# A change to a kernel

A Trainium2 kernel in raw Bass. Each change is traced through the code before it is run; then its result is given, and at the end why.

## The inputs

From the reference program:

~~~python
kernel_name = 'mk_gnn_preln_d4_gnn_r16_031f81'
~~~

The reference program's inputs, by name, type and shape:

~~~text
x: float32 [6250, 128]
src: int32 [100000]
dst: int32 [100000]
edge_attr_128: float32 [100000, 128]
L0_gnn_w1: float32 [128, 128]
L0_gnn_b1: float32 [128]
L0_gnn_w2: float32 [128, 128]
L0_gnn_b2: float32 [128]
L1_gnn_Wq: float32 [128, 128]
L1_gnn_bq: float32 [128]
L1_gnn_Wk: float32 [128, 128]
L1_gnn_bk: float32 [128]
L1_gnn_Wv: float32 [128, 128]
L1_gnn_bv: float32 [128]
L1_gnn_We: float32 [128, 128]
L1_gnn_Wskip: float32 [128, 128]
L1_gnn_bskip: float32 [128]
L1_gnn_Wbeta: float32 [384, 1]
L1_gnn_ln_gamma: float32 [128]
L1_gnn_ln_beta: float32 [128]
L2_gnn_W_neigh1: float32 [128, 128]
L2_gnn_b_neigh1: float32 [128]
L2_gnn_W_self1: float32 [128, 128]
L2_gnn_b_self1: float32 [128]
L2_gnn_W_neigh2: float32 [128, 128]
L2_gnn_b_neigh2: float32 [128]
L2_gnn_W_self2: float32 [128, 128]
L2_gnn_b_self2: float32 [128]
L3_gnn_W_src: float32 [128, 128]
L3_gnn_b_src: float32 [128]
L3_gnn_W_dst: float32 [128, 128]
L3_gnn_b_dst: float32 [128]
L3_gnn_W_edge: float32 [256, 128]
L3_gnn_b_edge: float32 [128]
L3_gnn_W_gate: float32 [384, 3]
L3_gnn_b_gate: float32 [3]
~~~

## The kernel

This version passes the check below. Parts that the changes do not touch are left out, as marked.

~~~python
import numpy as np
import concourse.bass as bass
from concourse import mybir
from contextlib import ExitStack, contextmanager
P = 128
NODES, EDGES, D = 6250, 100000, 128
HEADS = 8
HEAD_DIM = D // HEADS
BLOCKS = -(-NODES // P)
TAIL = NODES - (BLOCKS - 1) * P
TILES = -(-EDGES // P)
STEPS_MAX = TILES + BLOCKS - 1
U = 4
PARTS = 4
TURN = PARTS * U
TURNS = -(-STEPS_MAX // TURN)
STEPS = TURNS * TURN
# ... lines 18 to 24 left out
COLS = TILE_PAD
# ... lines 26 to 29 left out
BATCH = 4
BATCHES = TILE_PARTS // BATCH
assert BATCHES * BATCH == TILE_PARTS
BATCH_TILES = BATCH * U
BATCH_PAIRS = BATCH_TILES // 2
LATER = 512.0
SPLIT = 3 * D
HALF_BLOCKS = (BLOCKS - BLOCKS // 2, BLOCKS // 2)
assert VBLOCKS % 2 == 0
ZERO_GROUP = 4
# ... lines 40 to 47 stand in the diff
GROUP = 7
GROUPS = BLOCKS // GROUP
assert GROUPS * GROUP == BLOCKS
# ... lines 51 to 53 left out
ATT_W = D + HEADS
GATE_W = D + 4
RUNS = P // HEADS
# ... lines 57 to 76 left out
def wait(engine, sem, value):
    if not (isinstance(value, int) and value <= 0):
        engine.wait_ge(sem, value)
def edge_loop(engine, stages, turns=TURNS):
# ... lines 81 to 99 left out
class Chain:
    def __init__(self, engine, sem):
        self.engine, self.sem, self.count, self.turn = engine, sem, 0, None
    def after(self, instruction):
        instruction.then_inc(self.sem, 1)
        self.count += 1
        self.engine.wait_ge(self.sem, self.count if self.turn is None else self.turn + self.count)
    @contextmanager
    def loop(self, turns, per_turn):
        base = self.count
        with self.engine.Fori(0, turns) as i:
            self.turn = i * per_turn
            yield i
            assert self.count - base == per_turn, (self.count - base, per_turn)
        self.turn = None
        self.count = base + turns * per_turn
def program(nc, a, out):
    F32, I32, BF16 = mybir.dt.float32, mybir.dt.int32, mybir.dt.bfloat16
    ALU, ACT, AX = mybir.AluOpType, mybir.ActivationFunctionType, mybir.AxisListType
    PE, DVE, SP, ACTIVATION = (mybir.EngineType.PE, mybir.EngineType.DVE, mybir.EngineType.SP,
                               mybir.EngineType.Activation)
    ds = bass.ds
    with ExitStack() as ctx:
# ... lines 123 to 128 left out
        def part(buffer, at, shape, dtype=F32):
            size = int(np.prod(shape)) * (2 if dtype == BF16 else 4) // 4
            v = buffer[:, at:at + size]
            if dtype != F32:
                v = v.bitcast(dtype)
            if len(shape) > 1:
                names = "abc"[:len(shape)]
                v = v.rearrange(f"p ({' '.join(names)}) -> p {' '.join(names)}", **dict(zip(names[1:], shape[1:])))
            return v
# ... lines 138 to 154 left out
        stat = sb("stat", [P, 8, BLOCKS])
# ... lines 156 to 163 left out
        address = sb("address", [P, COLS], I32)
# ... lines 165 to 176 left out
        w_skip_beta, b_skip_beta = sb("w_skip_beta", [P, 1]), sb("b_skip_beta", [P, 1])
# ... lines 178 to 185 left out
        rows_flat, hot_flat, attr_t_flat, edge_flat, hot_t_flat, value_flat = (
# ... lines 187 to 196 left out
        small_flat = small[:].rearrange("p a b -> p (a b)")
# ... lines 198 to 209 left out
        stage_o = part(edge_flat, 0, (GROUP, D))
# ... lines 211 to 231 left out
        before = sb("before", [P, CHUNKS], I32)
# ... lines 233 to 243 left out
        other = part(acc_flat, weigh_at + 4 * P, (COLS,), I32)
        is_later = part(acc_flat, weigh_at + 4 * P + COLS, (2, BATCH_TILES), I32)
# ... lines 246 to 253 stand in the diff
        v_begun = part(t_flat, COLS + VBLOCKS, (PAIR_CHUNKS, VBLOCKS))
        tri = part(hot_t_flat, 2 * TILE_CHUNKS * BLOCKS, (P,))
# ... lines 256 to 282 left out
        def sem(name):
            if name not in sems:
                sems[name] = ctx.enter_context(nc.semaphore(name))
            return sems[name]
# ... lines 287 to 294 left out
        def bias(name, n=BLOCKS):
            return biases[:, BIASES.index(name), :].unsqueeze(1).broadcast_to((P, n, D))
        def weight(name):
            return weights_once[:, WEIGHTS_ONCE.index(name), :] if name in WEIGHTS_ONCE else weights[:, WEIGHTS.index(name), :]
        def registers(engine_type, row, at, count, top):
            _, values = nc.values_load_multi_w_load_instructions(
                row[0:1, ds(at, count)], engines=[engine_type], min_val=0, max_val=top,
# ... lines 302 to 305 left out
        def gathers(pool, k, table, width, sources, free):
            for n in range(GATHER_TURNS[k] * PARTS):
                r = n % PARTS
                if n >= PARTS:
                    free(n - PARTS)
                for u in range(U):
# ... lines 312 to 319 stand in the diff
                nc.vector.tensor_tensor(hot[:, r * U:(r + 1) * U, :], iota[:].unsqueeze(1).broadcast_to((P, U, P)),
                                        rel_col[:, ds((i * PARTS + r) * U, U)].unsqueeze(2).broadcast_to((P, U, P)),
                                        ALU.is_equal).then_inc(sem("hot_ready"), 1)
            return step
        class Sums:
            def __init__(self, order, hot0, width, first, ring, into=(acc_flat,)):
# ... lines 326 to 329 left out
                self.done0 = order * STEPS
# ... lines 331 to 346 left out
                    pe.sem_inc(sem("turn"), 1)
# ... lines 348 to 369 left out
            def end(self, dve):
                dve.wait_ge(sem("win_added"), self.added0 + TURN + STEPS)
# ... lines 372 to 381 left out
        def zero_sp(sp):
            def fill(g):
                for v in range(g * ZERO_GROUP, (g + 1) * ZERO_GROUP):
                    sp.dma_start(adj[v].rearrange("p (k f) -> p k f", f=GROUP * P),
                                 zeros.unsqueeze(1).broadcast_to((P, GROUPS, GROUP * P))).then_inc(zero_in[g % 2], 16)
# ... lines 387 to 393 left out
        def scatter_pool(pool, first, last):
            for n in range(first * BATCH, last * BATCH):
# ... lines 396 to 398 left out
                if n >= PARTS:
                    pool.wait_ge(adj_out[r], 16 * U * (n // PARTS))
                    pool.sem_inc(sem("parts_landed"), 1)
# ... lines 402 to 410 stand in the diff
                pool.wait_ge(adj_out[r], 16 * tiles)
                pool.sem_inc(sem("parts_landed"), 1)
        def pairs_dve(dve, chain):
            chain.after(nc.vector.tensor_tensor(tri, iota[:], step_no[:, 0:1].broadcast_to((P, P)), ALU.is_ge))
# ... lines 415 to 417 left out
            chain.after(nc.vector.tensor_tensor(weigh[:, 0, 0:P], iota[:], step_no[:, 0:1].broadcast_to((P, P)), ALU.is_lt))
# ... lines 419 to 441 left out
            nc.vector.tensor_tensor(v_begun, v_tops.unsqueeze(1).broadcast_to((P, PAIR_CHUNKS, VBLOCKS)),
                                    pair_small[:, 5, :].unsqueeze(2).broadcast_to((P, PAIR_CHUNKS, VBLOCKS)), ALU.is_ge).then_inc(sem("asked"), 1)
# ... lines 444 to 500 left out
        def same_dve(dve, chain, first, last):
# ... lines 502 to 507 left out
                dve.sem_inc(sem("turn"), 1)
                nc.vector.tensor_tensor(address[:, tiles], address[:, tiles], is_later[:, half, :], ALU.bitwise_xor).then_inc(sem("targets_ready"), 1)
            def batch(m, half):
                dve.wait_ge(key_in[half], (m - half) * 8 + 16)
                for k in range(BATCH_TILES):
                    at = ds(m * BATCH_TILES + k, 1)
                    ins = nc.vector.scalar_tensor_tensor(same[:, k, :], key_rows[:, half, k // 2, :], key_col[:, at], weigh[:, k % 2, :],
# ... lines 515 to 537 left out
                act.sem_inc(sem("turn"), 1)
# ... lines 539 to 565 left out
        def node_ends_pe(pe):
# ... lines 567 to 570 left out
            for b in range(BLOCKS):
# ... lines 572 to 574 left out
                ins = nc.tensor.transpose(banks(k % 2)[:, b % U * P:(b % U + 1) * P], bcast_col(node_v[:, 2, b:b + 1]), ident[:])
# ... lines 576 to 584 left out
        def v_steps_dve(dve, chain):
            def col(k):
                return v_small[:, k:k + 1]
            number = step_no[:, 0:1]
# ... lines 589 to 718 left out
                act.sem_inc(sem("turn"), 1)
# ... lines 720 to 728 left out
                dve.sem_inc(sem("turn"), 1)
                nc.vector.tensor_tensor(one(y, v), one(y, v), banks(s)[:, D:2 * D], ALU.add).then_inc(sem("y_middle"), 1)
                dve.wait_ge(sem("y_middle"), j * VBLOCKS + v + 1)
                dve.sem_inc(sem("turn"), 1)
# ... lines 733 to 767 left out
        def group(v, g):
            return v[:, ds(g * GROUP, GROUP), :]
# ... lines 770 to 797 left out
                dve.sem_inc(sem("g_used"), 1)
# ... lines 799 to 804 left out
                products.outputs[1][2](g, products.output(dve, g, 1)).then_inc(sem("g_used"), 1)
# ... lines 806 to 808 left out
        class Products:
# ... lines 810 to 815 left out
            def number(self, g, o):
                return g * len(self.outputs) + o
# ... lines 818 to 823 left out
            def act(self, act, ahead=lambda g: None):
                ahead(0)
                ahead(1)
                for g in range(GROUPS):
                    self.copy(act, g)
                    if g + 2 < GROUPS:
                        ahead(g + 2)
            def pe(self, pe, sums=0):
                def turn(g):
                    pe.wait_ge(sem(self.event), g + 1)
                    wait(pe, sem("g_t_copied"), self.src0 + g)
                    for j in range(GROUP):
                        last = nc.tensor.transpose(banks(0, 2)[:, j * P:(j + 1) * P], self.source[:, g * GROUP + j, :], ident[:])
                    last.then_inc(sem("g_t"), 1)
                def multiply(g):
                    pe.wait_ge(sem("g_t_copied"), self.src0 + (g + 1 if self.event is not None else 0))
                    for o, (matrix, columns, _) in enumerate(self.outputs):
                        wait(pe, sem("g_used"), self.out0 + max(self.number(g, o) - OUT_SETS + 1, 0))
                        pe.sem_inc(sem("turn"), 1)
                        for j in range(GROUP):
                            last = nc.tensor.matmul(self.place(g, o)[:, j, 0:columns], self.turned(g)[:, j, :], matrix, start=True, stop=True)
                        last.then_inc(sem("g_out"), 1)
                if self.event is None:
                    for g in range(GROUPS):
                        multiply(g)
                    return
                turn(0)
                for g in range(GROUPS):
                    if g + 1 < GROUPS:
                        turn(g + 1)
                    if g == 0:
                        wait(pe, sem("sum_added"), sums)
                    multiply(g)
            def output(self, engine, g, o):
                engine.wait_ge(sem("g_out"), self.out0 + self.number(g, o) + 1)
                engine.sem_inc(sem("turn"), 1)
                return self.place(g, o)[:, :, 0:self.outputs[o][1]]
            def outputs_dve(self, dve, g):
                for o, (_, _, take) in enumerate(self.outputs):
                    take(g, self.output(dve, g, o)).then_inc(sem("g_used"), 1)
            def dve(self, dve, ahead=lambda g: None, behind=lambda g: None):
                for g in range(GROUPS):
                    ahead(g)
                    self.outputs_dve(dve, g)
                    behind(g)
        def with_bias(target, name):
            return lambda g, src: nc.vector.tensor_tensor(group(target, g), src, bias(name, GROUP), ALU.add)
# ... lines 871 to 879 left out
        def take_queries(g, src):
            return nc.vector.scalar_tensor_tensor(group(t, g), src, 1.0 / HEAD_DIM ** 0.5, bias("L1_bq", GROUP), ALU.mult, ALU.add)
        def take_logits(g, src):
            wide = b_logit[:].unsqueeze(1).broadcast_to((P, GROUP, 8))
            nc.vector.tensor_tensor(group(logits_src, g), src[:, :, 0:4], wide[:, :, 0:4], ALU.add)
            return nc.vector.tensor_tensor(group(logits_dst, g), src[:, :, 4:8], wide[:, :, 4:8], ALU.add)
        def take_skip(g, src):
            return nc.vector.tensor_scalar(stat[:, 6, ds(g * GROUP, GROUP)], src[:, :, 0], b_skip_beta[:], None, ALU.add)
# ... lines 888 to 895 stand in the diff
                                            (weight("L3_Wedge_src"), D, lambda g, src: nc.vector.tensor_copy(group(h, g), src))],
                          turned=lambda g: group(t, g))
        p_gate_dst = Products(None, h, [(weight("L3_Wedge_dst"), D, with_bias(w, "L3_b_edge")), (weight("L3_Wdst"), D, with_bias(t, "L3_b_dst"))],
                              turned=lambda g: group(t, g))
        def root_act(act, m):
            act.wait_ge(sem("var_ready"), m + 1)
            nc.scalar.activation(stat[:, 4, :], stat[:, 3, :], ACT.Sqrt).then_inc(sem("root_ready"), 1)
        def rsqrt_dve(dve, chain, m, result):
            dve.wait_ge(sem("root_ready"), m + 1)
            chain.after(nc.vector.reciprocal(stat[:, 5, :], stat[:, 4, :]))
            chain.after(nc.vector.tensor_tensor(stat[:, 6, :], stat[:, 5, :], stat[:, 5, :], ALU.mult))
# ... lines 907 to 916 left out
        def norm_end(dve, chain, norm, m, halves=halves):
# ... lines 918 to 923 left out
            nc.vector.scalar_tensor_tensor(stat[:, 3, :], stat[:, 0, :], 0.25, stat[:, 2, :], ALU.mult, ALU.add).then_inc(sem("var_ready"), 1)
            chain.after(nc.vector.tensor_tensor(stat[:, 1, :], mean_even, mean_odd, ALU.add))
            rsqrt_dve(dve, chain, m, stat[:, 7, :])
            nc.vector.scalar_tensor_tensor(stat[:, 2, :], stat[:, 1, :], -0.5, stat[:, 7, :], ALU.mult, ALU.mult).then_inc(sem("norm_ready"), 1)
        def norm_rows(norm, source, function, event):
            def rows_of(act, g, target):
                for j in range(GROUP):
                    b = g * GROUP + j
                    last = nc.scalar.activation(target[:, ds(b, 1), :].rearrange("p b f -> p (b f)"),
                                                source[:, ds(b, 1), :].rearrange("p b f -> p (b f)"), function,
                                                bias=stat[:, 2, ds(b, 1)], scale=stat[:, 7, ds(b, 1)])
# ... lines 935 to 972 left out
        def att_load(sp, n, r):
            row0 = registers(SP, row0_row, n * U, U, (TILES - 1) * P)
            wait(sp, sem("att_turned"), n - PARTS + 1)
            for u in range(U):
                sp.dma_start(attr[:, r * U + u, :], a["attr"][ds(row0[u], P), :]).then_inc(attr_in[r], 16)
# ... lines 978 to 981 left out
        def value_load(sp, m, turn, r):
            wait(sp, sem("win_done"), (m - PARTS + 1) * U)
            sp.sem_inc(sem("turn"), 1)
            sp.wait_ge(value_out[r % RING2], turn * 32 + (16 * (r // RING2) + 16))
            sp.sem_inc(sem("turn"), 1)
            sp.dma_start(msg_att[:, r * U:(r + 1) * U, 0:D], d_value[:, ds(m * U, U), :]).then_inc(value_in[r], 16)
        def value_store(sp, n, r):
            sp.wait_ge(sem("kv_done"), n + 1)
            sp.dma_start(d_value[:, ds(n * U, U), :], value[:, r % RING2 * U:(r % RING2 + 1) * U, :]).then_inc(value_out[r % RING2], 16)
        def att_sp(sp, k):
            def step(i, r):
# ... lines 993 to 999 left out
                if summed_in_loop(k, m):
                    if isinstance(m, int) and m == 0:
                        sp.wait_ge(sem("h_moved"), 16)
                        sp.wait_ge(sem("x_added"), GROUPS)
# ... lines 1004 to 1038 left out
        def weighed(engine, of, turn, r):
            engine.wait_ge(sem("exp_ready"), FIRST_PIECE[of + 1])
            engine.wait_ge(value_in[r], 16 * (turn + FIRST_PART[of] // PARTS + 1))
            engine.sem_inc(sem("turn"), 1)
            at = msg_att[:, r * U:(r + 1) * U, 0:D].rearrange("p u (h d) -> p u h d", h=HEADS)
            return at, part_weights(of, turn, r).unsqueeze(3).broadcast_to((P, U, HEADS, HEAD_DIM))
# ... lines 1045 to 1051 stand in the diff
            for n in range(ALL_PARTS):
                r = n % PARTS
                if n >= PARTS:
                    pool.wait_ge(sem("kv_done"), n - PARTS + 1)
# ... lines 1056 to 1063 stand in the diff
            for m in range(TAIL_PART, ALL_PARTS):
                k = stretch_of(m)
                pool.wait_ge(sem("exp_ready"), FIRST_PIECE[k + 1])
                tail_values_arrived(pool, m)
                at = tail_message(m)[:, :, 0:D].rearrange("p u (h d) -> p u h d", h=HEADS)
                wide = part_weights(k, (m - FIRST_PART[k]) // PARTS, m % PARTS).unsqueeze(3).broadcast_to((P, U, HEADS, HEAD_DIM))
                pool.tensor_tensor(at, at, wide, ALU.mult).then_inc(sem("msg_ready"), 1)
        def weights_act(act, m, of, turn, r):
            wait(act, sem("win_done"), (m - PARTS + 1) * U)
            act.sem_inc(sem("turn"), 1)
            nc.scalar.activation(msg_att[:, r * U:(r + 1) * U, D:ATT_W], part_weights(of, turn, r), ACT.Copy).then_inc(sem("msg_weights"), 1)
        def hot_act(act, m, r, nth):
# ... lines 1076 to 1079 left out
            act.sem_inc(sem("turn"), 1)
            rows_r = hot_sum[:, r * U:(r + 1) * U, :]
            nc.scalar.activation(rows_r, rows_r, ACT.Relu, bias=1.0, scale=-1.0).then_inc(sem("hot_by_act"), 1)
        def load_resets(act, k, first, last):
            runs = d_reset[FIRST_PART[k] * U:FIRST_PART[k + 1] * U, :].rearrange("(j q) e -> j (q e)", j=RUNS)
            for j in range(first, last):
                act.dma_start(resets_all[j * HEADS:(j + 1) * HEADS, 0:RUN_PARTS[k] * U * P], runs[j, :].partition_broadcast(HEADS)).then_inc(sem("resets_in"), 16)
        RESETS_FROM, RESETS_AT_ONCE = 3, 2
        def att_act(act, k):
            def copy(n, r):
                act.wait_ge(sem("att_turned"), n + 1)
                wait(act, sem("eq_done"), n - RING2 + 1)
                nc.scalar.activation(attr_t[:, r % RING2], banks(0), ACT.Copy).then_inc(sem("att_copied"), 1)
                nc.scalar.activation(hot_t[:, r % RING2], banks(1), ACT.Copy).then_inc(sem("att_copied"), 1)
            def step(i, r):
                copy(part_of(k, i, r, 0)[0], r)
                m, of, turn, rm = part_of(k, i, r, WEIGHT_BACK)
                if summed_in_loop(k, m):
                    if isinstance(m, int) and m == 0:
                        act.wait_ge(sem("h_moved"), 16)
                        act.wait_ge(sem("x_added"), GROUPS)
# ... lines 1101 to 1126 left out
        def tail_act(act):
            act.wait_ge(sem("exp_ready"), FIRST_PIECE[STRETCHES])
            for m in range(TAIL_PART, ALL_PARTS):
# ... lines 1130 to 1133 left out
                if m % 2:
# ... lines 1135 to 1139 left out
                    nc.scalar.activation(rows_m, rows_m, ACT.Relu, bias=1.0, scale=-1.0).then_inc(sem("hot_by_act"), 1)
        def att_pe(pe, k):
# ... lines 1142 to 1154 left out
                pe.sem_inc(sem("turn"), 1)
# ... lines 1156 to 1162 left out
            def sums(m, r):
# ... lines 1164 to 1167 left out
                pe.sem_inc(sem("turn"), 1)
# ... lines 1169 to 1200 left out
                pe.sem_inc(sem("turn"), 1)
# ... lines 1202 to 1209 left out
        def att_dve(dve, chain, k):
# ... lines 1211 to 1220 left out
            def score_part(n, of, turn, r, m):
# ... lines 1222 to 1226 left out
                sums = summed_in_loop(k, m)
# ... lines 1228 to 1242 left out
                dve.sem_inc(sem("turn"), 1)
# ... lines 1244 to 1293 left out
            last.then_inc(sem("turned"), 1)
# ... lines 1295 to 1300 left out
                last.then_inc(sem("turned"), 1)
# ... lines 1302 to 1316 left out
        def max_dve(dve, chain, k):
# ... lines 1318 to 1328 left out
            dve.wait_ge(sem("turned"), turned_before(k) + 1)
# ... lines 1330 to 1377 left out
            for g in range(RUN_PARTS[k]):
                dve.wait_ge(sem("turned"), turned_before(k) + 2 + g)
                at = scores[k % 2][:, g * U * P:(g + 1) * U * P]
                nc.vector.tensor_tensor(at, at, banks(4 + g), ALU.subtract).then_inc(sem("turn_used"), 1)
            if k:
                dve.wait_ge(sem("rescale_wide"), k)
                nc.vector.tensor_copy(rescale, banks(4)[:, 0:ATT_W]).then_inc(sem("turn_used"), 1)
                dve.wait_ge(sem("turn_used"), USED[k + 1])
        def rescale_dve(dve, chain, k):
            block, = registers(DVE, block_row, FIRST_PART[k] * U, 1, BLOCKS - 1)
            nodes = att_acc[:, ds(block, 1), :].rearrange("p b f -> p (b f)")
            dve.wait_ge(sem("win_added"), TURN + FIRST_PART[k] * U)
            chain.after(nc.vector.tensor_tensor(rescale, nodes, rescale, ALU.mult))
            chain.after(nc.vector.tensor_tensor(nodes, nodes, rescale, ALU.add))
        def beta_act(act):
            act.wait_ge(sem("beta_dve"), 1)
# ... lines 1394 to 1424 stand in the diff
            dve.sem_inc(sem("beta_dve"), 1)
            with chain.loop(GROUPS, 1) as g:
                dve.wait_ge(sem("mix_scaled"), g + 1)
                dve.sem_inc(sem("turn"), 1)
# ... lines 1429 to 1451 stand in the diff
                at = target[:, ds(b, 1), :].rearrange("p b f -> p (b f)")
                last = nc.scalar.activation(at, at, ACT.Copy, scale=factor(b))
            last.then_inc(sem(event), 1)
        def mix_act(act):
            act.wait_ge(sem("beta_dve"), 2)
            with act.Fori(0, GROUPS) as g:
                act.wait_ge(sem("mix_out"), g + 1)
                act.sem_inc(sem("turn"), 1)
                scale_nodes(act, g, t, lambda b: stat[:, 2, ds(b, 1)], "mix_scaled")
# ... lines 1461 to 1464 left out
        def gate_pool(pool):
            for g in (GROUPS - 2, GROUPS - 1):
                pool.wait_ge(*gate_stored(g))
            pool.wait_ge(sem("g_out"), p_gate.out0 + p_gate.number(GROUPS, 0))
            gathers(pool, GATE_PASS, tab_gate, GATE_ROW, src_col, lambda n: pool.wait_ge(sem("gate_msg"), n + 1))
        def gate_act(act):
# ... lines 1471 to 1473 left out
            def copy(i, r):
                n = i * PARTS + r
                act.wait_ge(sem("gate_turned"), n + 1)
                wait(act, sem("gate_logits"), n - RING2 + 1)
# ... lines 1478 to 1489 left out
        def gate_pe(pe):
            def turn(i, r):
                n = i * PARTS + r
                pe.wait_ge(sem("hot_ready"), GATE_HOT0 + n + 1)
                wait(pe, sem("gate_copied"), n)
# ... lines 1495 to 1497 left out
            def logits(i, r):
# ... lines 1499 to 1501 left out
                wait(pe, sem("gate_in"), n - RING2 + 1)
                pe.sem_inc(sem("turn"), 1)
# ... lines 1504 to 1509 left out
            sums = gate_sums.step_pe(pe, lambda r, u: msg_gate[:, r * U + u, :], arrived)
            edge_loop(pe, [(1, logits), (3, sums), (0, turn)])
        def gate_dve(dve, chain):
            def logits(i, r):
# ... lines 1514 to 1519 left out
                nc.vector.tensor_reduce(gate_max[r % RING2], z[:, :, 0:3], AX.X, ALU.max).then_inc(sem("gate_step"), 1)
                dve.wait_ge(sem("gate_step"), 4 * n + 2)
                nc.vector.tensor_tensor(z, z, gate_max[r % RING2].unsqueeze(2).broadcast_to((P, U, 4)),
                                        ALU.subtract).then_inc(sem("gate_in"), 1)
            def gates(i, r):
                n, e = i * PARTS + r, gate_exp[r % RING2]
                dve.wait_ge(sem("gate_exp"), n + 1)
                nc.vector.tensor_reduce(gate_sum[r % RING2], e[:, :, 0:3], AX.X, ALU.add).then_inc(sem("gate_step"), 1)
                dve.wait_ge(sem("gate_step"), 4 * n + 3)
                nc.vector.reciprocal(gate_max[r % RING2], gate_sum[r % RING2]).then_inc(sem("gate_step"), 1)
                dve.wait_ge(sem("gate_step"), 4 * n + 4)
                nc.vector.tensor_tensor(msg_gate[:, r * U:(r + 1) * U, D:D + 3], e[:, :, 0:3],
                                        gate_max[r % RING2].unsqueeze(2).broadcast_to((P, U, 3)), ALU.mult).then_inc(sem("gates_ready"), 1)
# ... lines 1533 to 1550 left out
            sums, sums2 = by_block(acc_flat, BLOCKS, GATE_W), by_block(h_flat, BLOCKS, GATE_W)
# ... lines 1552 to 1555 left out
                dve.sem_inc(sem("turn"), 1)
# ... lines 1557 to 1559 left out
                dve.sem_inc(sem("turn"), 1)
                nc.vector.tensor_tensor(group(x, g), at, group(w, g), ALU.add).then_inc(sem("out_ready"), 1)
        def gate_end_act(act):
            sums = by_block(acc_flat, BLOCKS, GATE_W)
            with act.Fori(0, GROUPS) as g:
                act.wait_ge(sem("gates_summed"), g + 1)
                act.sem_inc(sem("turn"), 1)
                scale_nodes(act, g, t, lambda b: sums[:, ds(b, 1), GATE1:GATE1 + 1].rearrange("p b f -> p (b f)"), "gate1_part")
        def gate_end_pool(pool):
            sums = by_block(acc_flat, BLOCKS, GATE_W)
            with pool.Fori(0, GROUPS) as g:
                pool.wait_ge(sem("gates_summed"), g + 1)
                pool.sem_inc(sem("turn"), 1)
# ... lines 1573 to 1575 left out
                pool.sem_inc(sem("turn"), 1)
# ... lines 1577 to 1579 left out
        def derived_pe(pe):
            pe.wait_ge(sem("weights_in"), 16 * 7)
            pe.wait_ge(sem("bias_wide"), 1)
            def product(at, n, pairs):
                for k, (left, right) in enumerate(pairs):
                    ins = nc.tensor.matmul(derived[:, at:at + n], left, right, start=k == 0, stop=k == len(pairs) - 1)
# ... lines 1586 to 1593 left out
        def derived_dve(dve, chain):
            dve.wait_ge(sem("weights_in"), 16 * 7)
            nc.vector.tensor_copy(bias_wide, bias_cols[:].unsqueeze(2).broadcast_to((P, 4, D))).then_inc(sem("bias_wide"), 1)
# ... lines 1597 to 1619 left out
        def _(sp):
# ... lines 1621 to 1623 left out
            for pairs, tiles in ((pair_dst, a["dst_tiles"]), (pair_src, a["src_tiles"])):
                sp.dma_start(pairs[:, 0:PAIR_CHUNKS - 1, :],
                             tiles[0:2 * full, :].rearrange("(c p h) e -> p c (h e)", p=P, h=2)).then_inc(sem("pairs_in"), 16)
                sp.dma_start(pairs[0:PAIRS - full, PAIR_CHUNKS - 1, :],
                             tiles[2 * full:TILES, :].rearrange("(p h) e -> p (h e)", h=2)).then_inc(sem("pairs_in"), 16)
# ... lines 1629 to 1643 left out
            with nc.allow_non_contiguous_dma(reason="small tables, once"):
# ... lines 1645 to 1647 left out
                for k, table in enumerate(d_steps):
                    sp.dma_start(step_rows[k:k + 1, :], table[0:STEPS].rearrange("(o n) -> o n", o=1)).then_inc(sem("window_in"), 16)
# ... lines 1650 to 1659 left out
            for g in range(GROUPS):
                sp.wait_ge(sem("g_used"), p_qkv.out0 + p_qkv.number(g, 1) + 1)
                for k, source in enumerate((acc, w)):
# ... lines 1663 to 1669 stand in the diff
            tail_sp(sp)
            dense_sp(sp, 2)
            dense_sp(sp, 3)
            with nc.allow_non_contiguous_dma(reason="four logits of each node"):
                for g in range(GROUPS):
                    sp.wait_ge(sem("g_used"), p_gate.out0 + p_gate.number(g, 2) + 1)
# ... lines 1676 to 1685 left out
        def _(pool):
# ... lines 1687 to 1702 left out
            pool.memset(shift, 0.0).then_inc(sem("shifts"), 1)
            pool.memset(last_first, 0.0).then_inc(sem("shifts"), 1)
            pool.wait_ge(sem("shifts"), 2)
            pool.affine_select(out=shift, in_=shift, compare_op=ALU.not_equal, fill=1.0, base=1,
                               pattern=[[-1, P]], channel_multiplier=1).then_inc(sem("shifts"), 1)
            pool.affine_select(out=last_first, in_=last_first, compare_op=ALU.not_equal, fill=1.0, base=1 - P,
                               pattern=[[-1, P]], channel_multiplier=1).then_inc(sem("shifts"), 1)
# ... lines 1710 to 1717 left out
                    pool.indirect_dma_start(edge_i[:, k * CHUNKS + c, :], None, tiles,
                                            bass.IndirectOffsetOnAxis(step_i[:, 0, c:c + 1], 0)).then_inc(sem("step_rows"), 16)
            scatter_pool(pool, FIRST_BATCHES, BATCHES)
# ... lines 1721 to 1727 stand in the diff
        def _(act):
            counts_act(act)
# ... lines 1730 to 1739 left out
            act.wait_ge(sem("norm_ready"), 2)
            p_qkv.act(act, lambda g: norm_rows(1, x, ACT.Relu, "qkv_ready")(act, g, h))
# ... lines 1742 to 1748 stand in the diff
            norm_act(act, 2, w, w, ACT.Identity, "att_normed")
            root_act(act, 4)
# ... lines 1751 to 1761 left out
        def _(pe):
# ... lines 1763 to 1769 left out
            pe.wait_ge(sem("shifts"), 4)
# ... lines 1771 to 1788 left out
            p_q.pe(pe)
            pe.wait_ge(sem("g_used"), p_q.out0 + p_q.number(GROUPS, 0))
# ... lines 1791 to 1797 stand in the diff
            dense_pe(pe, 3)
            p_gate.pe(pe)
            p_gate_dst.pe(pe)
            pe.wait_ge(sem("g_used"), p_gate_dst.out0 + p_gate_dst.number(GROUPS, 0))
            gate_pe(pe)
        @block.vector
        def _(dve):
# ... lines 1805 to 1816 left out
            nc.vector.tensor_tensor(place_from, iota[:].unsqueeze(1).broadcast_to((P, TILE_CHUNKS, P)),
                                    places.unsqueeze(2).broadcast_to((P, TILE_CHUNKS, P)), ALU.is_ge).then_inc(sem("tiles_compared"), 1)
# ... lines 1819 to 1863 left out
            nc.vector.tensor_scalar(stat[:, 3, :], deg, 1.0, None, ALU.add).then_inc(sem("var_ready"), 1)
# ... lines 1865 to 1886 left out
            nc.vector.tensor_copy(src_col[:], ps[:, STEP_PAD:STEP_PAD + STEPS]).then_inc(sem("cols_ready"), 1)
# ... lines 1888 to 1893 left out
            def scaled_rows(g):
                dve.wait_ge(sem("h0_ready"), g + 1)
                nc.vector.tensor_tensor(group(acc, g), group(t, g), group_nodes(dinv[:], g), ALU.mult).then_inc(sem("source_ready"), 1)
# ... lines 1897 to 1900 left out
            def second_rows(g):
                nc.vector.tensor_tensor(group(acc, g), group(acc, g), group_nodes(half_dinv2[:], g), ALU.mult).then_inc(sem("source_ready"), 1)
# ... lines 1903 to 1906 left out
            def l0_stats(g):
                dve.wait_ge(sem("g_used"), p_l0.out0 + g + 1)
                norm_stats(x, g)
# ... lines 1910 to 1918 stand in the diff
                att_dve(dve, chain, k)
            tail_dve(dve, chain)
            att_end_dve(dve, chain)
# ... lines 1922 to 1925 left out
            chain.after(nc.vector.tensor_tensor(x, x, bias("L2_bn2"), ALU.add))
# ... lines 1927 to 1941 left out
            def zero(g):
                dve.wait_ge(*gate_stored(g))
                dve.sem_inc(sem("turn"), 1)
                for flat in (acc_flat, h_flat):
                    nc.vector.tensor_copy(flat[:, ds(g * GROUP * D, GROUP * D)], zero_col.broadcast_to((P, GROUP * D))).then_inc(sem("gate_zeroed"), 1)
# ... lines 1947 to 1997 left out
~~~

## The check

Each version is built for the chip and then run in the instruction-level simulator with its race detector on. The run must end, and the outputs must be finite and agree with the reference within bounds. A version can fail by a data race, a semaphore race, a deadlock, NaN or inf, wrong values, a read of memory that it has not written, or a refusal by the build. The simulator fills memory that was never written with NaN and refuses most reads of bytes that still belong to an earlier tile. The race detector takes semaphore waits and drains, with what follows from them, as order. Queue order serves between TensorE's matmuls and transposes, except in the row-tile case below; on another engine it does not order a compute instruction's write after an earlier compute instruction's read, whatever the distance. It also counts as data races, when nothing orders them, two engines on one PSUM bank and 32-partition quadrant, reads included; two matmuls from different row tiles of one tiling mode into one bank and quadrant; and two Pool instructions in which different Q7 cores both read or both write the same 16 partitions, the cores being counted from each operand's start partition. A wait on an engine's compute instruction covers its earlier compute instructions. Most reads of SBUF or PSUM bytes last written under another tensor's name are refused, padding included.

## Change 1, to the kernel above

~~~diff
--- before.py
+++ after.py
@@ -40,8 +40,6 @@
 ZERO_GROUPS = VBLOCKS // ZERO_GROUP
 assert ZERO_GROUPS * ZERO_GROUP == VBLOCKS
 FIRST_BATCHES = 13
-SPREAD_FROM = 18 * BATCH_TILES
-SPREAD = TILES - SPREAD_FROM
 TILE_CHUNKS = -(-TILES // P)
 CHUNKS = -(-STEPS // P)
 STEP_PAD = CHUNKS * P
@@ -246,8 +244,6 @@
         minus = part(acc_flat, weigh_at + 4 * P + COLS + 2 * BATCH_TILES, (BATCH_TILES,))
         counted_all = part(value_flat, 0, (COLS,))
         place_col = part(t_flat, 0, (COLS,), I32)
-        pause = address[:, 0:2 * P]
-        early_pause = part(small_flat, 0, (2 * P,), BF16)
         key_rows = part(h_flat, 0, (2, BATCH_PAIRS, PAIR))
         same = part(hot_flat, 0, (BATCH_TILES, PAIR), BF16)
         v_tops = part(t_flat, COLS, (VBLOCKS,))
@@ -312,8 +308,6 @@
                     at = n * U + u
                     pool.indirect_dma_start(rows[:, r * U + u, 0:width], None, table,
                                             bass.IndirectOffsetOnAxis(sources[:, at:at + 1], 0)).then_inc(rows_in[r], 16)
-                    pool.wait_ge(sem("paced"), SPREAD + ATT_FILLS + at)
-                    pool.memset(pause, 0).then_inc(sem("paced"), 1)
         def step_hot(free=lambda i, r: None):
             def step(i, r):
                 free(i, r)
@@ -402,9 +396,6 @@
                 for tile in range(n * U, min((n + 1) * U, TILES)):
                     pool.indirect_dma_start(d_adj, bass.IndirectOffsetOnAxis(address[:, tile:tile + 1], 0),
                                             counts[:, tile:tile + 1], None).then_inc(adj_out[r], 16)
-                    if tile >= SPREAD_FROM:
-                        wait(pool, sem("paced"), tile - SPREAD_FROM)
-                        pool.memset(early_pause, 0.0).then_inc(sem("paced"), 1)
         def scatter_end(pool):
             for r in range(PARTS):
                 tiles = sum(1 for tile in range(TILES) if tile // U % PARTS == r)
@@ -888,8 +879,8 @@
         p_l0 = Products("l0_ready", acc, [(weight("L0_w1"), D, take_l0)], ACT.Relu)
         p_qkv = Products("qkv_ready", h, [(weight("L1_Wk"), D, with_bias(acc, "L1_bk")), (weight("L1_Wv"), D, with_bias(w, "L1_bv"))],
                          turned=lambda g: group(t, g))
-        p_q = Products(None, h, [(weight("L1_Wq"), D, take_queries)], turned=lambda g: group(t, g))
-        p_skip = Products("skip_ready", t, [(weight("L1_Wskip"), D, with_bias(t, "L1_bskip")), (w_skip_beta[:], 1, take_skip)])
+        p_q = Products(None, h, [(weight("L1_Wskip"), D, with_bias(h, "L1_bskip")), (w_skip_beta[:], 1, take_skip),
+                                 (weight("L1_Wq"), D, take_queries)], turned=lambda g: group(t, g))
         p_sage1 = Products("h2_ready", acc, [(weight("L2_Wn1t"), D, None), (weight("L2_Ws1t"), D, with_bias(t, "L2_bn1"))])
         p_sage2 = Products("h3_ready", t, [(weight("L2_Wn2t"), D, None), (weight("L2_Ws2t"), D, onto(x))], ACT.Relu)
         p_gate = Products("gate_ready", h, [(weight("L3_Wsrc"), D, with_bias(acc, "L3_b_src")), (w_logit[:], 8, take_logits),
@@ -1045,7 +1036,6 @@
         def weigh_dve(dve, of, turn, r):
             at, wide = weighed(dve, of, turn, r)
             nc.vector.tensor_tensor(at, at, wide, ALU.mult).then_inc(sem("msg_weighed"), 1)
-        ATT_FILLS = STEPS
         def att_pool(pool):
             pool.wait_ge(sem("table_out"), KV_TABLE)
             pool.wait_ge(sem("g_out"), p_qkv.out0 + p_qkv.number(GROUPS, 0))
@@ -1056,8 +1046,6 @@
                 for at in range(n * U, (n + 1) * U):
                     pool.indirect_dma_start(rows[:, r * U + at % U, 0:KV], None, tab_kv,
                                             bass.IndirectOffsetOnAxis(src_col[:, at:at + 1], 0)).then_inc(rows_in[r], 16)
-                    pool.wait_ge(sem("paced"), SPREAD + at)
-                    pool.memset(pause, 0).then_inc(sem("paced"), 1)
                 if n == PARTS - 1:
                     pool.memset(acc_flat[:], 0.0).then_inc(sem("sums_zeroed"), 1)
         def tail_pool(pool):
@@ -1394,31 +1382,32 @@
             nc.scalar.activation(stat[:, 1, :], stat[:, 0, :], ACT.Exp, scale=-1.0).then_inc(sem("beta_exp"), 1)
         def att_end_dve(dve, chain):
             sums = by_block(acc_flat, BLOCKS, ATT_W)
-            rz = part(edge_flat, GROUP * D, (GROUP, HEADS))
-            def attention(g):
-                steps = 4 * g
-                n = 0
-                def after(ins):
-                    nonlocal n
-                    n += 1
-                    ins.then_inc(sem("att_end"), 1)
-                    dve.wait_ge(sem("att_end"), steps + n)
-                at, rows_g = group(sums, g), group(w, g)
-                after(nc.vector.tensor_scalar(rz, at[:, :, D:ATT_W], 0.5, None, ALU.max))
-                after(nc.vector.reciprocal(rz, rz))
-                after(nc.vector.tensor_tensor(rows_g.rearrange("p b (h d) -> p b h d", h=HEADS),
-                                              at[:, :, 0:D].rearrange("p b (h d) -> p b h d", h=HEADS),
-                                              rz.unsqueeze(3).broadcast_to((P, GROUP, HEADS, HEAD_DIM)), ALU.mult))
-                after(nc.vector.tensor_tensor(stage_o, rows_g, bias("L1_Wbeta_out", GROUP), ALU.mult))
-                nc.vector.tensor_reduce(stat[:, 0, ds(g * GROUP, GROUP)], stage_o, AX.X, ALU.add).then_inc(sem("beta_out"), 1)
-                dve.wait_ge(sem("beta_out"), g + 1)
+            rz = part(edge_flat, 0, (BLOCKS, HEADS))
+            def by_head(v, g):
+                return group(v, g)[:, :, 0:D].rearrange("p b (h d) -> p b h d", h=HEADS)
+            def normalise(g):
+                nc.vector.tensor_tensor(by_head(w, g), by_head(sums, g), group(rz, g).unsqueeze(3).broadcast_to((P, GROUP, HEADS, HEAD_DIM)),
+                                        ALU.mult).then_inc(sem("att_out"), 1)
+            def weigh_out(g):
+                dve.wait_ge(sem("att_out"), g + 1)
+                nc.vector.tensor_tensor(group(h, g), group(w, g), bias("L1_Wbeta_out", GROUP), ALU.mult).then_inc(sem("out_weighed"), 1)
+            def sum_out(g):
+                dve.wait_ge(sem("out_weighed"), g + 1)
+                nc.vector.tensor_reduce(stat[:, 0, ds(g * GROUP, GROUP)], group(h, g), AX.X, ALU.add).then_inc(sem("beta_out"), 1)
+            chain.after(nc.vector.tensor_scalar(rz, sums[:, :, D:ATT_W], 0.5, None, ALU.max))
+            chain.after(nc.vector.reciprocal(rz, rz))
+            for n in range(GROUPS + 2):
+                if n < GROUPS:
+                    normalise(n)
+                if 0 <= n - 1 < GROUPS:
+                    weigh_out(n - 1)
+                if 0 <= n - 2:
+                    sum_out(n - 2)
+            dve.wait_ge(sem("beta_out"), GROUPS)
+            nc.vector.tensor_tensor(stat[:, 0, :], stat[:, 0, :], stat[:, 6, :], ALU.add).then_inc(sem("beta_dve"), 1)
             dve.wait_ge(sem("h_moved"), 32)
-            dve.sem_inc(sem("skip_ready"), GROUPS)
-            def skip_taken(g):
-                dve.wait_ge(sem("g_used"), p_skip.out0 + p_skip.number(g + 1, 0))
-                dve.sem_inc(sem("mix_in"), 1)
-            p_skip.dve(dve, attention, behind=skip_taken)
-            nc.vector.tensor_tensor(stat[:, 0, :], stat[:, 0, :], stat[:, 6, :], ALU.add).then_inc(sem("beta_dve"), 1)
+            for g in range(GROUPS):
+                nc.vector.tensor_tensor(group(t, g), group(t, g), group(w, g), ALU.subtract).then_inc(sem("mix_out"), 1)
             dve.wait_ge(sem("beta_exp"), 1)
             chain.after(nc.vector.tensor_scalar(stat[:, 1, :], stat[:, 1, :], 1.0, None, ALU.add))
             chain.after(nc.vector.reciprocal(stat[:, 2, :], stat[:, 1, :]))
@@ -1429,23 +1418,26 @@
                 chain.after(nc.vector.tensor_tensor(group(w, g), group(w, g), group(t, g), ALU.add))
                 norm_stats(w, g)
             norm_end(dve, chain, 2, 3)
-            with chain.loop(GROUPS, 1) as g:
+            def scale_rows(g):
+                dve.wait_ge(sem("att_normed"), g + 1)
+                nc.vector.tensor_tensor(group(w, g), group(w, g), bias("L1_gamma", GROUP), ALU.mult).then_inc(sem("att_weighted"), 1)
+            def shift_rows(g):
+                dve.wait_ge(sem("att_weighted"), g + 1)
+                nc.vector.tensor_tensor(group(w, g), group(w, g), bias("L1_beta", GROUP), ALU.add).then_inc(sem("att_affine"), 1)
+            def onto_x(g):
                 dve.wait_ge(sem("att_affine"), g + 1)
-                dve.sem_inc(sem("turn"), 1)
-                chain.after(nc.vector.scalar_tensor_tensor(group(x, g), group(w, g), 0.0, group(x, g), ALU.max, ALU.add))
+                nc.vector.scalar_tensor_tensor(group(x, g), group(w, g), 0.0, group(x, g), ALU.max, ALU.add).then_inc(sem("x_mixed"), 1)
+            def stats_of(g):
+                dve.wait_ge(sem("x_mixed"), g + 1)
                 norm_stats(x, g)
-        def att_end_pool(pool):
-            with pool.Fori(0, GROUPS) as g:
-                pool.wait_ge(sem("mix_in"), g + 1)
-                pool.sem_inc(sem("turn"), 1)
-                pool.tensor_tensor(group(t, g), group(t, g), group(w, g), ALU.subtract).then_inc(sem("mix_out"), 1)
-            with pool.Fori(0, GROUPS) as g:
-                pool.wait_ge(sem("att_normed"), g + 1)
-                pool.sem_inc(sem("turn"), 1)
-                pool.tensor_tensor(group(w, g), group(w, g), bias("L1_gamma", GROUP), ALU.mult).then_inc(sem("att_weighted"), 1)
-                pool.wait_ge(sem("att_weighted"), g + 1)
-                pool.sem_inc(sem("turn"), 1)
-                pool.tensor_tensor(group(w, g), group(w, g), bias("L1_beta", GROUP), ALU.add).then_inc(sem("att_affine"), 1)
+            for n in range(GROUPS + 1):
+                if n < GROUPS:
+                    scale_rows(n)
+                if n:
+                    stats_of(n - 1)
+                if n < GROUPS:
+                    shift_rows(n)
+                    onto_x(n)
         def scale_nodes(act, g, target, factor, event):
             for j in range(GROUP):
                 b = g * GROUP + j
@@ -1663,7 +1655,7 @@
                     sp.dma_start(blocks_of(node_rows(tab_kv)[:, :, k * D:(k + 1) * D], g), blocks_of(source, g)).then_inc(sem("table_out"), 16)
             sp.wait_ge(sem("window_in"), 16 * 2)
             att_sp_begin(sp)
-            sp.wait_ge(sem("qkv_ready"), GROUPS)
+            sp.wait_ge(sem("g_used"), p_q.out0 + p_q.number(GROUPS, 0))
             sp.dma_start(node_rows(d_h), h).then_inc(sem("h_moved"), 16)
             for k in range(STRETCHES):
                 att_sp(sp, k)
@@ -1721,7 +1713,6 @@
             scatter_end(pool)
             att_pool(pool)
             tail_pool(pool)
-            att_end_pool(pool)
             gate_pool(pool)
             gate_end_pool(pool)
         @block.scalar
@@ -1742,7 +1733,6 @@
             for k in range(STRETCHES):
                 att_act(act, k)
             tail_act(act)
-            p_skip.act(act)
             beta_act(act)
             mix_act(act)
             root_act(act, 3)
@@ -1791,7 +1781,6 @@
             for k in range(STRETCHES):
                 att_pe(pe, k)
             tail_pe(pe)
-            p_skip.pe(pe)
             p_sage1.pe(pe)
             dense_pe(pe, 2)
             p_sage2.pe(pe, 3 * VSTEPS)
@@ -1910,9 +1899,12 @@
             p_l0.dve(dve, behind=l0_stats)
             norm_end(dve, chain, 1, 2)
             p_qkv.dve(dve)
-            p_q.dve(dve)
-            for g in range(GROUPS):
-                nc.vector.tensor_tensor(group(x, g), group(x, g), group(h, g), ALU.add).then_inc(sem("x_added"), 1)
+            def residual(g):
+                for k in ((0, 1) if g == 0 else (g + 1,)):
+                    if k < GROUPS:
+                        nc.vector.tensor_tensor(group(x, k), group(x, k), group(h, k), ALU.add).then_inc(sem("x_added"), 1)
+                dve.wait_ge(sem("x_added"), g + 1)
+            p_q.dve(dve, residual)
             dve.wait_ge(sem("x_added"), GROUPS)
             dve.sem_inc(sem("win_added"), TURN)
             for k in range(STRETCHES):
~~~

### Trace

**1. Hunks in order.**
- `SPREAD_FROM` and `SPREAD` go.
- The views `pause` (over `address`) and `early_pause` (over `small_flat`) go.
- `gathers`, `scatter_pool` and `att_pool` lose the memset after each indirect DMA and the waits on `paced`; `ATT_FILLS` goes.
- `p_q` gets three outputs: Wskip into `h`, `w_skip_beta` into `stat[:, 6]`, Wq into `t`. `p_skip` goes.
- `att_end_dve`: `rz` becomes (49, 8) at `edge_flat` 0. Normalise, weigh (into `h`) and reduce are pipelined on `att_out`, `out_weighed`, `beta_out`. The subtraction `t - w` moves from Pool to DVE.
- Affine, residual and statistics after the norm move to DVE, with `x_mixed`. `att_end_pool` goes.
- SP stores `h` to `d_h` after `g_used` of all `p_q` outputs.
- Calls of `att_end_pool`, `p_skip.act`, `p_skip.pe` go. `residual` runs as `ahead` of `p_q.dve`.

**2. Pacing removed.** Question: did the waits on `paced` order anything besides Pool with itself? The increments came from Pool memsets and the printed waits are Pool's. Slot reuse rests on other lines: `pool.wait_ge(adj_out[r], 16 * U * (n // PARTS))`, `pool.wait_ge(sem("kv_done"), n - PARTS + 1)` and `free(n - PARTS)`. At n=4 in `att_pool` the wait is `kv_done` ≥ 1, at n=5 ≥ 2. The memset of `acc_flat` keeps its own `sums_zeroed` and follows the entry wait on `table_out`. The deleted memsets wrote only filler, over `address` and `small_flat`; no printed consumer wants those zeros. Unseen uses of the deleted names cannot be checked.

**3. `h` overwritten by the skip output.** Does `x + h` read `h` before it is replaced? `residual(0)` adds groups 0 and 1 and waits `x_added` ≥ 1; only then does output 0 of g=0 write group 0. `residual(3)` adds group 4 and waits ≥ 4, so group 3 was added. `residual(6)` has k=7, skipped, and waits ≥ 7. A DVE write after a DVE read therefore always has a semaphore between. The other readers of `h` are the PE transposes of `p_qkv`, which precede the `g_out` counts that `p_qkv.dve` waited for. ACT's writes of `h` precede those transposes through `qkv_ready`. `x` is rewritten only after ACT has read it, by the same chain.

**4. `t` as both stationary source and target.** `p_q` has `event` None, so its matmuls read `group(t, g)` as left by `p_qkv`. `take_queries(g)` overwrites that group. It is output o=2, whose wait is `g_out` ≥ out0 + 3g + 3; matmuls finish in program order on TensorE, so outputs 0 and 1 of the same g are finished too. Had Wq stayed first, the group would have been lost. The chosen order settles it.

**5. PSUM sets and counts.** number(g, o) = 3g + o, up to 20. `wait(pe, sem("g_used"), self.out0 + max(number - OUT_SETS + 1, 0))` frees each set whatever the count. Each take returns one instruction, so `g_used` rises by 21. Before, `p_q` (7) and `p_skip` (14) also gave 21, so a running `out0` keeps later values. `src0` is set in unseen lines; the removal takes both `p_skip`'s turns and its copies. The `w_skip_beta` output is one column per block, `src[:, :, 0]`, as before.

**6. Operands used earlier.** Are `w_skip_beta`, `b_skip_beta` and Wskip written by then? PE has no hidden lines between `p_q.pe` and the old `p_skip.pe` at block level, and DVE none between `p_q.dve` and `att_end_dve`. `derived_dve` must therefore stand in the parts before `p_q`, since the passing `p_skip` needed its results. PE's `g_used` waits in `p_qkv` come from later DVE instructions, and a wait covers the earlier ones. The load of Wskip is in unseen lines; PE's own wait on `weights_in`, in `derived_pe`, also lies before `p_q`. `weights_once` cannot be excluded by a printed line, yet Wskip formerly survived the whole attention, so no earlier overwrite follows.

**7. `stat[:, 6]` over the attention.** The printed other writer is `rsqrt_dve`, called in `norm_end(dve, chain, 1, 2)` before and `norm_end(dve, chain, 2, 3)` after the read `stat[:, 0] + stat[:, 6]`. It survives among printed lines.

**8. The store to `d_h`.** SP waits `g_used` ≥ out0 + 21, hence all takes into `h`. Those who reuse the space wait `h_moved` ≥ 16 (SP and ACT lines printed). `p_q` needs nothing SP issues later, so no cycle. `h_moved` ≥ 32 marks the reload, in an unseen line; since DVE formerly raised `skip_ready` for source `t` right after it, the reload goes to `t`. `t` now holds the biased skip rows, what `p_skip` used to compute.

**9. `att_end_dve`, pipeline.** Two `chain.after` instructions finish `rz` (392 words, inside the 952 used before). n=0: normalise 0. n=1: normalise 1, weigh 0 after `att_out` ≥ 1. n=2: normalise 2, weigh 1, sum 0 after `out_weighed` ≥ 1. n=8: sum 6. `beta_out` ≥ 7 precedes the addition of `stat[:, 6]`. Is `h` free here? Its attention use is bounded by PE's sums; `tail_dve` is unseen, but the final `sums` read at once needs them complete. The products in `h` are written before they are read.

**10. Mix.** `t - w` follows `h_moved` ≥ 32 and the `beta_out` wait, which covers the writes of `w`. ACT scales `t` after `mix_out` ≥ g+1; DVE writes `w` after `mix_scaled` ≥ g+1, so its earlier read of `w` is complete by that chain. `beta_dve` gets 1 from the addition, then 1 from `sem_inc` after `beta_exp`: waits 1 and 2 are unambiguous.

**11. Affine on DVE.** n=0: scale 0, shift 0 after `att_weighted` ≥ 1, `onto_x(0)` after `att_affine` ≥ 1. n=1: scale 1, stats 0 after `x_mixed` ≥ 1, shift 1, onto 1. n=7: stats 6 after `x_mixed` ≥ 7. Each in-place step waits for its predecessor. `norm_stats` with an int g is already used by `l0_stats`; what follows it is hidden, but the same ending, last statistics then `norm_end`, stands after `l0_stats`.

**12. Removed waits on Pool, PE, ACT.** Pool goes from `tail_pool` to `gate_pool`, which waits `gate_stored` for the last two groups and `g_out`. PE goes to `p_sage1`, which waits `h2_ready`, downstream of the norm and so of all attention reads of PSUM. ACT goes to `beta_act`, which waits `beta_dve` ≥ 1.

**13. Forecast.** No fault was found in the printed lines. The riskiest new access is the write of skip rows into `h`; `dve.wait_ge(sem("x_added"), g + 1)` and SP's wait on all of `p_q`'s `g_used` close it. What remains is unseen uses of the freed regions. The run should pass.

Verdict before the run: it passes the check (chance of passing: 80 in 100).

### Result

The version passed the check. It also gave the right result on a Trainium2 chip.

## Why change 1 passed

A near version failed with a data race:

~~~text
RaceCondition: Serialization hazard (Pool instruction with Q7 core 4 writing SBUF partitions 64-79 then Pool instruction with Q7 core 0 writing SBUF partitions 64-79): the earlier instruction is Pool instruction #20 and engine Pool is only synchronized with Pool instructions through #18 when the current instruction issues; two Q7 cores both reading, or both writing, the same 16 SBUF partitions at the same time can corrupt data and hang the Pool engine (seen on trn2 hardware). Make the Pool engine wait for the earlier instruction's completion before it issues the current one.
Earlier instruction:
[cut]
~~~

From that version to this one (the hunks that bear on the fault; 10 others are left out):

~~~diff
--- before.py
+++ after.py
@@ -247,7 +245,4 @@
         counted_all = part(value_flat, 0, (COLS,))
         place_col = part(t_flat, 0, (COLS,), I32)
-        FILL_FROM = 64
-        pause = address[FILL_FROM:P, 0:2 * P]
-        early_pause = part(small_flat, 0, (2 * P,), BF16)[FILL_FROM:P, :]
         key_rows = part(h_flat, 0, (2, BATCH_PAIRS, PAIR))
         same = part(hot_flat, 0, (BATCH_TILES, PAIR), BF16)
@@ -404,7 +397,4 @@
                     pool.indirect_dma_start(d_adj, bass.IndirectOffsetOnAxis(address[:, tile:tile + 1], 0),
                                             counts[:, tile:tile + 1], None).then_inc(adj_out[r], 16)
-                    if tile >= SPREAD_FROM:
-                        wait(pool, sem("paced"), tile - SPREAD_FROM)
-                        pool.memset(early_pause, 0.0).then_inc(sem("paced"), 1)
         def scatter_end(pool):
             for r in range(PARTS):
@@ -890,6 +880,6 @@
         p_qkv = Products("qkv_ready", h, [(weight("L1_Wk"), D, with_bias(acc, "L1_bk")), (weight("L1_Wv"), D, with_bias(w, "L1_bv"))],
                          turned=lambda g: group(t, g))
-        p_q = Products(None, h, [(weight("L1_Wq"), D, take_queries)], turned=lambda g: group(t, g))
-        p_skip = Products("skip_ready", t, [(weight("L1_Wskip"), D, with_bias(t, "L1_bskip")), (w_skip_beta[:], 1, take_skip)])
+        p_q = Products(None, h, [(weight("L1_Wskip"), D, with_bias(h, "L1_bskip")), (w_skip_beta[:], 1, take_skip),
+                                 (weight("L1_Wq"), D, take_queries)], turned=lambda g: group(t, g))
         p_sage1 = Products("h2_ready", acc, [(weight("L2_Wn1t"), D, None), (weight("L2_Ws1t"), D, with_bias(t, "L2_bn1"))])
         p_sage2 = Products("h3_ready", t, [(weight("L2_Wn2t"), D, None), (weight("L2_Ws2t"), D, onto(x))], ACT.Relu)
@@ -1912,7 +1900,10 @@
             norm_end(dve, chain, 1, 2)
             p_qkv.dve(dve)
-            p_q.dve(dve)
-            for g in range(GROUPS):
-                nc.vector.tensor_tensor(group(x, g), group(x, g), group(h, g), ALU.add).then_inc(sem("x_added"), 1)
+            def residual(g):
+                for k in ((0, 1) if g == 0 else (g + 1,)):
+                    if k < GROUPS:
+                        nc.vector.tensor_tensor(group(x, k), group(x, k), group(h, k), ALU.add).then_inc(sem("x_added"), 1)
+                dve.wait_ge(sem("x_added"), g + 1)
+            p_q.dve(dve, residual)
             dve.wait_ge(sem("x_added"), GROUPS)
             dve.sem_inc(sem("win_added"), TURN)
~~~

The place easiest to break is the new skip output written into `h` while the residual still needs `h`. `residual(g)` runs as `ahead` of group g's outputs and ends with `dve.wait_ge(sem("x_added"), g + 1)`, so group g has been added to `x` before `with_bias(h, "L1_bskip")` overwrites it. Wq, whose `take_queries` overwrites `t`, comes last of the three, after the matmuls that read that group of `t`.

The near version still has the old `p_q` and `p_skip`; its fault lies in the fills: `FILL_FROM = 64`, with `pause` and `early_pause` starting at partition 64. Cores are counted from the operand's start, so core 0 of such a memset writes 64-79, which core 4 writes in an instruction that starts at 0. The message names Pool instruction #20 against a synchronisation through #18. The later one is likely the first `early_pause` memset: `wait(pool, sem("paced"), tile - SPREAD_FROM)` has value 0 there, and `wait` emits nothing for 0.

The rule comes from the check and the message: two Pool instructions that nothing orders, in which different cores both read or both write the same 16 partitions, are enough, whatever the bytes. In the passing kernel before the change the fills began at partition 0, so each core kept its own partitions. Here the fills are gone, and no printed Pool compute line narrows its operands to some of the partitions.

The trace in hindsight. The forecast was right. Steps 3 and 4 decided it: `x_added` before the write into `h`, and Wq last over `t`.

Step 1 is false in "lose the memset after each indirect DMA": in `scatter_pool` the memset stood only under `if tile >= SPREAD_FROM`, that is from tile 288 of 782. It is also false in "Affine, residual and statistics after the norm move to DVE": the `scalar_tensor_tensor` onto `x` and `norm_stats(x, g)` already stood in `att_end_dve`, and only the two affine steps came from Pool.

Step 2 asked only about order "besides Pool with itself", so the rule on Q7 cores, which caught the near version, was left unexamined.

Steps 6, 8, 9 and 11 leaned on left-out lines: the Wskip load, the reload into `t`, `tail_dve` and `norm_stats`. The pass settles those doubts for the simulator, and the right result on the chip agrees.

To carry over. When Pool fills are added, moved or narrowed, check each operand's start partition against the earlier and later Pool instructions that nothing orders with them, since cores count from it. When an output is redirected onto a buffer still being read, find the per-group wait before the write.
